# Pipelining the FFN chunks across half-batch steps, with attention output moved to the query/key banks and the engine orders rearranged to match

A Trainium2 kernel in raw Bass, reviewed for correctness before it was run.

## The reference

~~~python
import numpy as np
import jax
import jax.numpy as jnp
def _softmax(x, axis=-1):
    return jax.nn.softmax(x, axis=axis)
def _gelu(x):
    return jax.nn.gelu(x, approximate=True)
def _silu(x):
    return jax.nn.silu(x)
def _sigmoid(x):
    return jax.nn.sigmoid(x)
def _layernorm(x, axis=-1, eps=1e-05):
    m = jnp.mean(x, axis=axis, keepdims=True)
    v = jnp.var(x, axis=axis, keepdims=True)
    return (x - m) / jnp.sqrt(v + eps)
def _scatter_add(tgt, idx, src, axis=0):
    return tgt.at[idx].add(src)
def _segment_sum(src, seg, n):
    return jax.ops.segment_sum(src, seg, n)
kernel_name = 'mk_prb_d1_jaxref_r4_2f3741'
def setup_inputs(seed: int=0):
    np.random.seed(seed)
    _w = jnp.asarray
    def _L0_attn_setup():
        import jax, jax.numpy as jnp
        import numpy as np
        B, N, C, H = (8, 1024, 256, 16)
        D = C // H
        EPS = 1e-12
        def _l2norm(x):
            n = jnp.sqrt(jnp.sum(x * x, axis=-1, keepdims=True))
            return x / jnp.maximum(n, EPS)
        key = jax.random.key(seed)
        ks = jax.random.split(key, 5)
        return {'x': jax.random.normal(ks[0], (B, N, C), dtype=jnp.float32), 'qkv_w': jax.random.normal(ks[1], (C, 3 * C), dtype=jnp.float32) * 0.02, 'qkv_b': jax.random.normal(ks[2], (3 * C,), dtype=jnp.float32) * 0.02, 'proj_w': jax.random.normal(ks[3], (C, C), dtype=jnp.float32) * 0.02, 'proj_b': jax.random.normal(ks[4], (C,), dtype=jnp.float32) * 0.02}
    _L0_attn_in = _L0_attn_setup()
    def _L0_ffn_setup():
        import jax, jax.numpy as jnp
        import numpy as np
        HIDDEN = 256
        INTER = 1024
        key = jax.random.key(seed)
        k1, k2, k3, k4, k5 = jax.random.split(key, 5)
        hidden_states = jax.random.normal(k1, (4, 512, HIDDEN), dtype=jnp.float32)
        W1 = jax.random.normal(k2, (HIDDEN, INTER), dtype=jnp.float32) * (1.0 / np.sqrt(HIDDEN))
        b1 = jax.random.normal(k3, (INTER,), dtype=jnp.float32) * 0.02
        W2 = jax.random.normal(k4, (INTER, HIDDEN), dtype=jnp.float32) * (1.0 / np.sqrt(INTER))
        b2 = jax.random.normal(k5, (HIDDEN,), dtype=jnp.float32) * 0.02
        return {'hidden_states': hidden_states, 'W1': W1, 'b1': b1, 'W2': W2, 'b2': b2}
    _L0_ffn_in = _L0_ffn_setup()
    _d = {'L0_attn_x': _L0_attn_in['x'], 'L0_attn_qkv_w': _L0_attn_in['qkv_w'], 'L0_attn_qkv_b': _L0_attn_in['qkv_b'], 'L0_attn_proj_w': _L0_attn_in['proj_w'], 'L0_attn_proj_b': _L0_attn_in['proj_b'], 'L0_ffn_W1': _L0_ffn_in['W1'], 'L0_ffn_b1': _L0_ffn_in['b1'], 'L0_ffn_W2': _L0_ffn_in['W2'], 'L0_ffn_b2': _L0_ffn_in['b2']}
    _x0 = _d['L0_attn_x']
    _d['L0_attn_x'] = jax.random.normal(jax.random.fold_in(jax.random.key(seed), 1), (8, 1024, 256), dtype=_x0.dtype)
    del _x0
    return _d
def reference(L0_attn_x, L0_attn_qkv_w, L0_attn_qkv_b, L0_attn_proj_w, L0_attn_proj_b, L0_ffn_W1, L0_ffn_b1, L0_ffn_W2, L0_ffn_b2):
    def _L0_attn_ref(x, qkv_w, qkv_b, proj_w, proj_b):
        import jax, jax.numpy as jnp
        import numpy as np
        B, N, C, H = (8, 1024, 256, 16)
        D = C // H
        EPS = 1e-12
        def _l2norm(x):
            n = jnp.sqrt(jnp.sum(x * x, axis=-1, keepdims=True))
            return x / jnp.maximum(n, EPS)
        b, n, c = x.shape
        qkv = (x @ qkv_w + qkv_b).reshape(b, n, 3, H, D)
        qkv = jnp.transpose(qkv, (2, 0, 3, 1, 4))
        q, k, v = (qkv[0], qkv[1], qkv[2])
        q = _l2norm(q)
        k = _l2norm(k)
        kv = jnp.einsum('bhnd,bhne->bhde', k, v)
        out = jnp.einsum('bhnd,bhde->bhne', q, kv)
        out = jnp.transpose(out, (0, 2, 1, 3)).reshape(b, n, c)
        return out @ proj_w + proj_b
    def _L0_ffn_ref(hidden_states, W1, b1, W2, b2):
        import jax, jax.numpy as jnp
        import numpy as np
        HIDDEN = 256
        INTER = 1024
        h = jax.nn.relu(jnp.einsum('bsh,hi->bsi', hidden_states, W1) + b1)
        return jnp.einsum('bsi,ih->bsh', h, W2) + b2
    x = L0_attn_x
    xn = _layernorm(x, axis=-1)
    x = x + _L0_attn_ref(xn, L0_attn_qkv_w, L0_attn_qkv_b, L0_attn_proj_w, L0_attn_proj_b) + _L0_ffn_ref(xn, L0_ffn_W1, L0_ffn_b1, L0_ffn_W2, L0_ffn_b2)
    return x
_drawn_inputs = setup_inputs
def setup_inputs(seed=0):
    import zlib
    import numpy as np
    out = dict(_drawn_inputs(seed))
    spreads = {}
    factors = {'L0_attn_proj_b': 6.418, 'L0_ffn_b1': 8.0, 'L0_ffn_b2': 6.418}
    for name, (base, spread) in spreads.items():
        noise = np.random.default_rng([zlib.crc32(name.encode()), seed]).standard_normal(out[name].shape)
        drawn = base * np.exp(spread * noise) if base else spread * noise
        out[name] = jnp.asarray(drawn.astype(out[name].dtype))
    for name, factor in factors.items():
        out[name] = (out[name] * factor).astype(out[name].dtype)
    return out
~~~

## The kernel before

This version passed the check below.

Parts that the change does not touch are left out, as marked.

~~~python
from contextlib import ExitStack
import numpy as np
import concourse.bass as bass
import concourse.mybir as mybir
F32, F32R = mybir.dt.float32, mybir.dt.float32r
ACT = mybir.ActivationFunctionType
ALU = mybir.AluOpType
AXIS = mybir.AxisListType
P = 128
BATCHES, TOKENS, C = 8, 1024, 256
HEADS = 16
D = C // HEADS
INTER = 1024
HALF = TOKENS // 2
TILES = HALF // P
PAIR = 2
PAIRS = TILES // PAIR
KC = C // P
JC = INTER // P
LN_EPS = 1e-5
NORM_EPS = 1e-12
RING = 4
PARTS = JC // 2
AHEAD = 2
BLOCK = 32
GROUPS = P // BLOCK
MOVES = GROUPS * GROUPS
def build(nc, x, qkv_w, qkv_b, proj_w, proj_b, w1, b1, w2, b2, out):
# ... lines 29 to 31 left out
    with ctx:
        def sb(name, shape, dtype=F32):
            return ctx.enter_context(nc.sbuf_tensor(name, shape, dtype))
        def bank(name):
            return ctx.enter_context(nc.psum_tensor(name, [P, 512], F32))
        def sem(name):
            return ctx.enter_context(nc.semaphore(name))
# ... lines 39 to 76 left out
        unread = sb("unread", [P, 1])
        w2_raw = sb("w2_raw", [P, JC, C])
        wvp_raw = sb("wvp_raw", [P, 2, KC, C])
        bias_ffn, ones_f32 = k_sum, bv_ks[:, 0, :]
        wqk_raw = qk[:, 0:KC, :]
        w1_raw = y_sb[:].rearrange("p u t c -> p (u t c)").rearrange("p (k n) -> p k n", k=KC)
        wv_raw, proj_raw = wvp_raw[:, 0], wvp_raw[:, 1]
        w_bank = [bank(f"w_bank{k}") for k in range(2)]
        v_bank = [bank(f"v_bank{k}") for k in range(2)]
        o_bank = [bank(f"o_bank{k}") for k in range(2)]
        g_bank = bank("g_bank")
        kv_bank = bank("kv_bank")
        ks_all = g_bank[:, 0:C]
        first_banks = [o_bank, [g_bank, kv_bank]]
        kv_raw = kv_bank[:].rearrange("p (g w n) -> p g w n", g=KC, w=2)
        x_loaded = [sem(f"x_loaded{u}") for u in range(2)]
# ... lines 93 to 109 left out
        xT_hi_done, xT_lo_done = sem("xT_hi_done"), sem("xT_lo_done")
        qk_ready, qk_biased, qk_sq_done, qk_ss_done = (sem(f"qk_{n}") for n in ("ready", "biased", "sq_done", "ss_done"))
        qk_v_done, qk_sd_done, qk_y0_done, qk_e1_done, qk_e2_done, qk_rn_done = (
            sem(f"qk_{n}_done") for n in ("v", "sd", "y0", "e1", "e2", "rn"))
        k_done, q_done = sem("k_done"), sem("q_done")
        k_hi_done, k_lo_done, k_sum_step = (sem(n) for n in ("k_hi_done", "k_lo_done", "k_sum_step"))
        ks_hi_done, ks_done = sem("ks_hi_done"), sem("ks_done")
# ... lines 117 to 120 left out
        y_ready = sem("y_ready")
        y_done = sem("y_done")
        g_hi_done, g_lo_done, kv_ready, bv_ks_done = (sem(n) for n in ("g_hi_done", "g_lo_done", "kv_ready", "bv_ks_done"))
        kv_biased, kv_sum_done, kv_masked, kv_hi_done, kv_done = (
            sem(n) for n in ("kv_biased", "kv_sum_done", "kv_masked", "kv_hi_done", "kv_done"))
        m_ready, m_hi_done, m_lo_done = sem("m_ready"), sem("m_hi_done"), sem("m_lo_done")
        o_ready, o_done = sem("o_ready"), sem("o_done")
        def wait(eng, semaphore, count):
            if not (isinstance(count, int) and count <= 0):
                eng.wait_ge(semaphore, count)
        def by_tile(columns):
# ... lines 132 to 134 left out
        def all_batches(eng, body, written_out=1):
            body(0, False)
            with eng.Fori(1, BATCHES - written_out) as b:
                body(b, False)
            for b in range(BATCHES - written_out, BATCHES):
                body(b, b == BATCHES - 1)
        block = ctx.enter_context(nc.Block())
        @block.sync
        def _(sp):
# ... lines 144 to 161 left out
            def load_y(b, u):
                if isinstance(b, int) and b == 0:
                    sp.wait_ge(w1_ready, PARTS)
                wait(sp, stored[u], 16 * b)
# ... lines 166 to 176 left out
            load_x(3, 1)
            def body(b, last):
                for u in range(2):
                    s = 2 * b + u
                    wait(sp, q_transposed, s + 1)
                    move(q_blocks, qT_lo[:, u].bitcast(F32), q_moved)
                    if u == 0:
                        load_y(b, 0)
                        load_y(b, 1)
                    if not last:
                        if not isinstance(b, int) or b < BATCHES - 2:
                            load_x(s + 4, u)
                        wait(sp, x_transposed, s + 1)
                        move(x_blocks, xT_raw[:], x_moved)
                pieces = 2 if last else 1
                tiles = TILES // pieces
                for u in range(2):
                    for n in range(pieces):
                        wait(sp, o_done, 4 * b + 2 * u + 2 // pieces * (n + 1))
                        sp.dma_start(out_halves[2 * b + u][:, n * tiles * C:(n + 1) * tiles * C],
                                     y_sb[:, u, n * tiles:(n + 1) * tiles, :].rearrange("p t c -> p (t c)")
                                     ).then_inc(stored[u], 16)
            all_batches(sp, body, 2)
            for u in range(2):
                sp.wait_ge(stored[u], 16 * (BATCHES + 1))
        @block.gpsimd
        def _(pool):
# ... lines 204 to 208 left out
            def add_bias(b, u):
                wait(pool, y_loaded[u], 16 * (b + 1))
                nc.gpsimd.tensor_tensor(y_sb[:, u], y_sb[:, u],
                                        bias_out[:].unsqueeze(1).to_broadcast([P, TILES, C]),
                                        ALU.add).then_inc(y_set, 1)
            def split_k(s):
                wait(pool, k_hi_done, s + 1)
# ... lines 216 to 218 left out
            def sum_k(s, u):
                k = qk[:, :, C:2 * C]
                wait(pool, k_done, s + 1)
                if u == 0:
                    nc.gpsimd.tensor_tensor(k_sum[:], k[:, 0], k[:, 1], ALU.add).then_inc(k_sum_step, 2)
                    rest = range(2, TILES)
                else:
                    rest = range(TILES)
                for t in rest:
                    wait(pool, k_sum_step, TILES * s + t)
                    nc.gpsimd.tensor_tensor(k_sum[:], k_sum[:], k[:, t], ALU.add).then_inc(k_sum_step, 1)
            def split_k_sum(b):
                wait(pool, kv_ready, b)
                wait(pool, ks_hi_done, b + 1)
                nc.gpsimd.tensor_tensor(ks_lo[:], k_sum[:], ks_hi[:].bitcast(F32),
                                        ALU.subtract).then_inc(ks_done, 1)
            def qT_low(s, u):
                wait(pool, qT_hi_done, KC * (s + 1))
                half = (slice(None), u)
# ... lines 238 to 266 left out
                                        ALU.subtract).then_inc(w2_ready, 1)
            split_xn(0, 0)
            pool.wait_ge(bias_o_loaded, 32)
            nc.gpsimd.tensor_tensor(bias_out[:], bias_out[:], bias_ffn[:], ALU.add).then_inc(bias_out_ready, 1)
            pool.wait_ge(bias_out_ready, 1)
            def body(b, last):
                first = isinstance(b, int) and b == 0
                for u in range(2):
                    s = 2 * b + u
                    split_k(s)
                    sum_k(s, u)
                    if u == 1:
                        split_k_sum(b)
                    if first and u == 0:
                        split_xn(1, 1)
                    qT_low(s, u)
                    add_bias(b, u)
                    if first and u == 0:
                        pool.wait_ge(wvp_loaded, 32)
                        nc.gpsimd.tensor_copy(wv_hi[:], wv_raw).then_inc(wvp_hi_ready, 1)
                        nc.gpsimd.tensor_copy(proj_hi[:], proj_raw).then_inc(wvp_hi_ready, 1)
                        pool.wait_ge(wvp_hi_ready, 2)
                        nc.gpsimd.tensor_tensor(wv_lo[:], wv_raw, wv_hi[:].bitcast(F32),
                                                ALU.subtract).then_inc(wvp_ready, 1)
                        nc.gpsimd.tensor_tensor(proj_lo[:], proj_raw, proj_hi[:].bitcast(F32),
                                                ALU.subtract).then_inc(wvp_ready, 1)
                    if not last:
                        split_xn(s + 2, u)
            all_batches(pool, body)
        @block.scalar
        def _(act):
            def copy(to, what):
                return nc.scalar.activation(to, what, ACT.Copy)
            def ln_sqrt(s):
                wait(act, ln_v_done, s + 1)
                nc.scalar.activation(ln_sd[:], ln_v[:], ACT.Sqrt).then_inc(ln_sd_done, 1)
            def xn_high(s, u):
                wait(act, xn_done, s + 1)
                wait(act, g_done, s - 1)
                copy(xn_hi[:, u], xn[:]).then_inc(xn_hi_done, 1)
            def k_sum_high(b):
                wait(act, k_sum_step, 2 * TILES * (b + 1))
                wait(act, kv_ready, b)
                copy(ks_hi[:], k_sum[:]).then_inc(ks_hi_done, 1)
# ... lines 311 to 314 left out
            def xT_high(s, u):
                wait(act, x_moved, 16 * MOVES * (s - 1))
                for k in range(KC):
                    copy(xT_hi[:, u, k, :], xT_raw[:, k, :]).then_inc(xT_hi_done, 1)
            def qk_square(s, t):
                wait(act, qk_biased, TILES * s + t + 1)
                wait(act, qk_ss_done, TILES * s + t - 1)
                nc.scalar.activation(qk_sq[:, t % 2, :], qk[:, t, :], ACT.Square).then_inc(qk_sq_done, 1)
            def qk_sqrt(s):
                wait(act, qk_v_done, s + 1)
                nc.scalar.activation(qk_sd[:], qk_v[:], ACT.Sqrt).then_inc(qk_sd_done, 1)
            def k_high(s):
                wait(act, k_done, s + 1)
                wait(act, g_done, s)
                copy(k_hi[:], qk[:, :, C:2 * C]).then_inc(k_hi_done, 1)
            def h_chunk(s, j):
                wait(act, h_ready, JC * s + j + 1)
                nc.scalar.activation(h_hi[:, j % RING, :], w_bank[j % 2][:], ACT.Relu, bias=bias_h[:, j:j + 1])
                nc.scalar.activation(w_bank[j % 2][:], w_bank[j % 2][:], ACT.Relu,
                                     bias=bias_h[:, j:j + 1]).then_inc(h_done, 1)
            def qT_high(s, u):
                wait(act, q_moved, 16 * MOVES * (s + 1))
                for k in range(KC):
# ... lines 338 to 361 left out
                cols = (slice(None), slice(None), slice(part * 2 * P, (part + 1) * 2 * P))
                copy(w1_hi[cols], w1_raw[cols]).then_inc(w1_hi_ready, 1)
            ln_sqrt(1)
            qk_square(0, 0)
            qk_square(0, 1)
            act.wait_ge(w2_loaded, 16)
            for part in range(PARTS):
                rows = (slice(None), slice(part * 2, (part + 1) * 2))
                copy(w2_hi[rows], w2_raw[rows]).then_inc(w2_hi_ready, 1)
                if part < 2:
                    qk_square(0, part + 2)
            xn_high(0, 0)
            act.wait_ge(bias_h_loaded, 16)
            act.wait_ge(bias_v_loaded, 16)
            qk_sqrt(0)
            def body(b, last):
                first = isinstance(b, int) and b == 0
                for u in range(2):
                    s = 2 * b + u
                    h_chunk(s, 0)
                    h_chunk(s, 1)
                    if first and u == 0:
                        xT_high_first(1, 1)
                    k_high(s)
                    h_chunk(s, 2)
                    if first and u == 0:
                        xn_high(1, 1)
                    h_chunk(s, 3)
                    if u == 1:
                        k_sum_high(b)
                    h_chunk(s, 4)
                    if not last:
                        ln_sqrt(s + 2)
                    qT_high(s, u)
                    if u == 1:
                        g_high(b)
                    h_chunk(s, 5)
                    ahead = not (last and u == 1)
                    if ahead:
                        qk_square(s + 1, 0)
                    if not last:
                        xn_high(s + 2, u)
                    h_chunk(s, 6)
                    if ahead:
                        qk_square(s + 1, 1)
                    if u == 1:
                        scale_k_sum(b)
                    h_chunk(s, 7)
                    if ahead:
                        qk_square(s + 1, 2)
                        qk_square(s + 1, 3)
                    if u == 1:
                        m_high(b)
                    if ahead:
                        qk_sqrt(s + 1)
                    if not last:
                        xT_high(s + 2, u)
            all_batches(act, body)
        @block.vector
        def _(dve):
            def less(to, whole, high):
                return nc.vector.tensor_tensor(to, whole, high.bitcast(F32), ALU.subtract)
            def rsqrt(s, v, sd, y0, e, to, sd_done, y0_done, e1_done, e2_done, to_done):
                wait(dve, sd_done, s + 1)
                nc.vector.reciprocal(y0, sd).then_inc(y0_done, 1)
                wait(dve, y0_done, s + 1)
                nc.vector.tensor_tensor(e, v, y0, ALU.mult).then_inc(e1_done, 1)
                wait(dve, e1_done, s + 1)
                nc.vector.scalar_tensor_tensor(e, e, -0.5, y0, ALU.mult, ALU.mult).then_inc(e2_done, 1)
                wait(dve, e2_done, s + 1)
                nc.vector.scalar_tensor_tensor(to, e, 1.5, y0, ALU.add, ALU.mult).then_inc(to_done, 1)
                wait(dve, to_done, s + 1)
            def variance(s, b, u):
                first = isinstance(s, int) and s == 0
                if first:
                    wait(dve, x_first_loaded, 16)
                else:
                    wait(dve, x_loaded[u], 16 * (b + 1))
                for t in range(TILES):
                    if first and t == TILES // 2:
                        wait(dve, x_loaded[0], 16)
                    done = nc.vector.bn_stats(ln_parts[:, t, :], x_sb[:, u, t, :])
                done.then_inc(ln_parts_done, 1)
                wait(dve, ln_parts_done, s + 1)
                even, odd = ln_parts[:, :, 0:3], ln_parts[:, :, 3:6]
                nc.vector.tensor_tensor(ln_sum[:], even[:, :, 1], odd[:, :, 1], ALU.add)
                nc.vector.tensor_tensor(ln_dif[:], even[:, :, 1], odd[:, :, 1], ALU.subtract)
                nc.vector.tensor_tensor(ln_m2[:], even[:, :, 2], odd[:, :, 2], ALU.add).then_inc(ln_sums_done, 1)
                wait(dve, ln_sums_done, s + 1)
                nc.vector.tensor_scalar(ln_mean[:], ln_sum[:], 0.5, None, ALU.mult)
                nc.vector.tensor_scalar(ln_m2[:], ln_m2[:], 1.0 / C, LN_EPS, ALU.mult, ALU.add)
                nc.vector.scalar_tensor_tensor(ln_dif[:], ln_dif[:], 0.25, ln_dif[:], ALU.mult,
                                               ALU.mult).then_inc(ln_terms_done, 1)
                wait(dve, ln_terms_done, s + 1)
                nc.vector.tensor_tensor(ln_v[:], ln_m2[:], ln_dif[:], ALU.add).then_inc(ln_v_done, 1)
                wait(dve, ln_v_done, s + 1)
            def normalise(s, u):
                rsqrt(s, ln_v[:], ln_sd[:], ln_y0[:], ln_e[:], ln_rstd[:],
                      ln_sd_done, ln_y0_done, ln_e1_done, ln_e2_done, ln_rstd_done)
                if isinstance(s, int) and s <= 2:
                    wait(dve, xT_ready, KC * s)
                else:
                    wait(dve, x_transposed, s - 2)
                wait(dve, xn_split_done, s)
                for t in range(TILES):
                    done = nc.vector.tensor_scalar(xn[:, t, :], x_sb[:, u, t, :], ln_mean[:, t:t + 1],
                                                   ln_rstd[:, t:t + 1], ALU.subtract, ALU.mult)
                done.then_inc(xn_done, 1)
            def transpose_blocks(to, token_major, done):
                for a in range(PAIRS):
                    pair = token_major[:, a * PAIR:(a + 1) * PAIR, :].rearrange("p b (k j c) -> p b k j c", k=KC, c=BLOCK)
                    last = nc.vector.transpose(to[:, :, :, a].rearrange("p j k c b -> p b k j c"), pair)
                last.then_inc(done, 1)
            def transpose_x(s):
                wait(dve, xn_done, s + 1)
                wait(dve, x_moved, 16 * MOVES * (s - 2))
                transpose_blocks(x_blocks, xn[:], x_transposed)
            def transpose_q(s):
                wait(dve, q_done, s + 1)
                wait(dve, q_moved, 16 * MOVES * s)
                transpose_blocks(q_blocks, qk[:, :, 0:C], q_transposed)
            def xT_low_first(s, u):
                for k in range(KC):
                    wait(dve, xT_hi_done, KC * s + k + 1)
                    less(by_tile(xT_lo[:, u, k, :]), in_pairs(first_banks[u][k][:]),
                         by_tile(xT_hi[:, u, k, :])).then_inc(xT_lo_done, 1)
            def xT_low(s, u):
                for k in range(KC):
                    wait(dve, xT_hi_done, KC * s + k + 1)
                    less(xT_lo[:, u, k, :], xT_raw[:, k, :], xT_hi[:, u, k, :]).then_inc(xT_lo_done, 1)
            def add_qk_bias(s, t):
                if t == 0:
                    wait(dve, q_transposed, s)
                    wait(dve, k_lo_done, s)
                    wait(dve, k_sum_step, TILES * s)
                wait(dve, qk_ready, TILES * s + t + 1)
                nc.vector.tensor_tensor(qk[:, t, :], v_bank[t % 2][:], bias_qk[:], ALU.add).then_inc(qk_biased, 1)
            def sum_squares(s, t):
                wait(dve, qk_sq_done, TILES * s + t + 1)
                nc.vector.tensor_reduce(qk_v[:, t, :], qk_sq[:, t % 2, :].rearrange("p (h d) -> p h d", d=D),
                                        AXIS.X, ALU.add).then_inc(qk_ss_done, 1)
            def bound(s):
                wait(dve, qk_ss_done, TILES * (s + 1))
                nc.vector.tensor_scalar(qk_v[:], qk_v[:], NORM_EPS * NORM_EPS, None, ALU.max).then_inc(qk_v_done, 1)
            def norms(s):
                wait(dve, qk_v_done, s + 1)
                rsqrt(s, qk_v[:], qk_sd[:], qk_y0[:], qk_e[:], qk_rn[:],
                      qk_sd_done, qk_y0_done, qk_e1_done, qk_e2_done, qk_rn_done)
            def divide(n, done):
                part = qk[:, :, n * C:(n + 1) * C].rearrange("p t (h d) -> p t h d", d=D)
                by = qk_rn[:, :, n * HEADS:(n + 1) * HEADS].unsqueeze(3).to_broadcast([P, TILES, HEADS, D])
                nc.vector.tensor_tensor(part, part, by, ALU.mult).then_inc(done, 1)
            def h_low(s, j):
                wait(dve, h_done, JC * s + j + 1)
                less(h_lo[:, j % RING, :], w_bank[j % 2][:], h_hi[:, j % RING, :]).then_inc(h_lo_done, 1)
            def g_low(b):
                wait(dve, g_hi_done, b + 1)
                less(g_lo, g_bank[:].rearrange("p (k n) -> p k n", k=KC), g_hi).then_inc(g_lo_done, 1)
            def mask_kv(b):
                wait(dve, bv_ks_done, b + 1)
                nc.vector.tensor_tensor(kv[:], kv_raw[:, :, 0, :], bv_ks[:], ALU.add).then_inc(kv_biased, 1)
                wait(dve, kv_biased, b + 1)
                nc.vector.tensor_tensor(kv[:], kv_raw[:, :, 1, :], kv[:], ALU.add).then_inc(kv_sum_done, 1)
                wait(dve, kv_sum_done, b + 1)
                nc.vector.tensor_tensor(kv[:], kv[:], head_mask[:], ALU.mult).then_inc(kv_masked, 1)
                wait(dve, kv_masked, b + 1)
                nc.vector.tensor_copy(kv_hi[:], kv[:]).then_inc(kv_hi_done, 1)
                wait(dve, kv_hi_done, b + 1)
                less(kv_lo[:], kv[:], kv_hi[:]).then_inc(kv_done, 1)
            def m_low(b):
                wait(dve, m_hi_done, b + 1)
                less(m_lo[:], g_bank[:].rearrange("p (k n) -> p k n", k=KC), m_hi[:]).then_inc(m_lo_done, 1)
            def add_ffn(b, n):
                wait(dve, y_ready, 2 * b + n + 1)
                wait(dve, y_set, 2 * b + 1)
                tiles = y_sb[:, 0, 2 * n:2 * n + 2, :].rearrange("p t c -> p (t c)")
                nc.vector.tensor_tensor(tiles, o_bank[n][:], tiles, ALU.add).then_inc(y_done, 1)
            def add_attention(b, n):
                u, pair = n // 2, n % 2
                wait(dve, o_ready, 4 * b + n + 1)
                if u == 0:
                    wait(dve, y_done, 2 * b + n + 1)
                else:
                    wait(dve, y_set, 2 * b + 2)
                y = y_sb[:, u, 2 * pair:2 * pair + 2, :].rearrange("p t c -> p (t c)")
                nc.vector.tensor_tensor(y, (o_bank if u else w_bank)[pair][:], y, ALU.add).then_inc(o_done, 1)
            variance(0, 0, 0)
            normalise(0, 0)
            dve.wait_ge(wqk_hi_ready, 1)
            less(wqk_lo[:], wqk_raw, wqk_hi[:]).then_inc(wqk_ready, 1)
            xT_low_first(0, 0)
            variance(1, 0, 1)
            dve.wait_ge(bias_qk_loaded, 16)
            for t in range(TILES):
                add_qk_bias(0, t)
                if t:
                    sum_squares(0, t - 1)
            sum_squares(0, TILES - 1)
            bound(0)
            normalise(1, 1)
            def body(b, last):
                first = isinstance(b, int) and b == 0
                for u in range(2):
                    s = 2 * b + u
                    ahead = not (last and u == 1)
                    if first or u == 1:
                        norms(s)
                        divide(1, k_done)
                    h_low(s, 0)
                    if first and u == 0:
                        xT_low_first(1, 1)
                    elif ahead:
                        xT_low(s + 1, 1 - u)
                    h_low(s, 1)
                    divide(0, q_done)
                    h_low(s, 2)
                    transpose_q(s)
                    h_low(s, 3)
                    if ahead:
                        add_qk_bias(s + 1, 0)
                    if not last:
                        variance(s + 2, b + 1, u)
                    h_low(s, 4)
                    if ahead:
                        sum_squares(s + 1, 0)
                    if not last:
                        normalise(s + 2, u)
                    if u == 1:
                        g_low(b)
                    if not last:
                        transpose_x(s + 2)
                    h_low(s, 5)
                    if ahead:
                        add_qk_bias(s + 1, 1)
                        sum_squares(s + 1, 1)
                    h_low(s, 6)
                    if u == 1:
                        mask_kv(b)
                    if ahead:
                        add_qk_bias(s + 1, 2)
                        sum_squares(s + 1, 2)
                    h_low(s, 7)
                    if ahead:
                        add_qk_bias(s + 1, 3)
                        sum_squares(s + 1, 3)
                        bound(s + 1)
                    if u == 1:
                        m_low(b)
                        add_attention(b, 0)
                        add_attention(b, 1)
                        if not last:
                            norms(s + 1)
                            divide(1, k_done)
                        add_attention(b, 2)
                        add_attention(b, 3)
                    else:
                        add_ffn(b, 0)
                        add_ffn(b, 1)
            all_batches(dve, body)
        @block.tensor
        def _(pe):
            def product(to, left, right, first=True, last=True, shared=False):
                nc.tensor.matmul(to, left[0], right[0], start=first, stop=False, skip_group_check=shared)
                nc.tensor.matmul(to, left[0], right[1], start=False, stop=False, skip_group_check=shared)
                return nc.tensor.matmul(to, left[1], right[0], start=False, stop=last, skip_group_check=shared)
            def tile(t):
                return slice(t * P, (t + 1) * P)
            def of_tile(columns, t):
                first = t // PAIR * P * PAIR + t % PAIR
                return columns[:, first:(t // PAIR + 1) * P * PAIR:PAIR]
            def transpose_x(s, u):
                wait(pe, xn_done, s + 1)
                for k in range(KC):
                    for t in range(TILES):
                        done = nc.tensor.transpose(first_banks[u][k][:, tile(t)], xn[:, t, k * P:(k + 1) * P], ident[:])
                    done.then_inc(xT_ready, 1)
            def query_key(s, u, t):
                if t == 0:
                    wait(pe, xT_hi_done, KC * (s + 1))
                    wait(pe, xT_lo_done, KC * (s + 1))
                wait(pe, qk_biased, TILES * s + t - 1)
                for k in range(KC):
                    done = product(v_bank[t % 2][:],
                                   (of_tile(xT_hi[:, u, k, :], t), of_tile(xT_lo[:, u, k, :], t)),
                                   (wqk_hi[:, k, :], wqk_lo[:, k, :]), k == 0, k == KC - 1)
                done.then_inc(qk_ready, 1)
            def ffn_up(s, batch, u, j):
                if j < 2 and u == 0:
                    wait(pe, o_done, 4 * batch - 3 + j)
                if isinstance(s, int) and s == 0:
                    wait(pe, w1_ready, j // 2 + 1)
                wait(pe, h_lo_done, JC * s + j - 1)
                for k in range(KC):
                    done = product(w_bank[j % 2][:],
                                   (w1_hi[:, k, tile(j)], w1_lo[:, k, tile(j)]),
                                   (xT_hi[:, u, k, :], xT_lo[:, u, k, :]), k == 0, k == KC - 1)
                done.then_inc(h_ready, 1)
            def ffn_down(s, batch, u, j):
                if j == 0:
                    if u == 0:
                        wait(pe, o_done, 4 * batch)
                    else:
                        wait(pe, y_done, 2 * batch + 2)
                if isinstance(s, int) and s == 0:
                    wait(pe, w2_ready, j // 2 + 1)
                wait(pe, h_lo_done, JC * s + j + 1)
                r = j % RING
                for t in range(TILES):
                    to = o_bank[t // 2][:, (t % 2) * C:(t % 2 + 1) * C]
                    done = product(to, (of_tile(h_hi[:, r, :], t), of_tile(h_lo[:, r, :], t)),
                                   (w2_hi[:, j, :], w2_lo[:, j, :]),
                                   j == 0 and t % 2 == 0, j == JC - 1 and u == 0, shared=True)
                    if j == JC - 1 and u == 0 and t % 2:
                        done.then_inc(y_ready, 1)
            def gather(s, b, u):
                wait(pe, xn_split_done, s + 1)
                wait(pe, k_hi_done, s + 1)
                wait(pe, k_lo_done, s + 1)
                if u == 0:
                    wait(pe, m_lo_done, b)
                if isinstance(s, int) and s == 0:
                    wait(pe, xT_lo_done, 2 * KC)
                for t in range(TILES):
                    for k in range(KC):
# ... lines 686 to 690 left out
            def key_value(b):
                wait(pe, ks_done, b + 1)
                wait(pe, g_lo_done, b + 1)
                wait(pe, kv_sum_done, b)
                nc.tensor.matmul(ks_all, ones[:], ks_hi[:], start=True, stop=False)
                nc.tensor.matmul(ks_all, ones[:], ks_lo[:], start=False, stop=True)
                for g in range(KC):
                    heads = slice(g * P, (g + 1) * P)
                    for k in range(KC):
                        nc.tensor.matmul(kv_raw[:, g, :, :], wv_hi[:, k, heads], g_parts[:, k, :, heads],
                                         start=g == 0 and k == 0, stop=False, skip_group_check=True)
                        done = nc.tensor.matmul(kv_raw[:, g, 0, :], wv_lo[:, k, heads], g_hi[:, k, heads],
                                                start=False, stop=g == KC - 1 and k == KC - 1, skip_group_check=True)
                done.then_inc(kv_ready, 1)
            def project(b):
                wait(pe, kv_done, b + 1)
                for g in range(KC):
                    done = product(g_bank[:, g * C:(g + 1) * C], (kv_hi[:, g, :], kv_lo[:, g, :]),
                                   (proj_hi[:, g, :], proj_lo[:, g, :]))
                done.then_inc(m_ready, 1)
            def attend(b):
                wait(pe, m_lo_done, b + 1)
                wait(pe, qT_lo_done, 2 * b + 1)
                for t in range(2 * TILES):
                    second = t >= TILES
                    if t == TILES:
                        wait(pe, qT_lo_done, 2 * b + 2)
                    u = 1 if second else 0
                    bank_of = (o_bank if second else w_bank)[t % TILES // 2]
                    for g in range(KC):
                        done = product(bank_of[:, (t % 2) * C:(t % 2 + 1) * C],
                                       (of_tile(qT_hi[:, u, g, :], t % TILES), of_tile(qT_lo[:, u, g, :], t % TILES)),
                                       (m_hi[:, g, :], m_lo[:, g, :]),
                                       g == 0 and not second, g == KC - 1, shared=second)
                    if t % 2:
                        done.then_inc(o_ready, 1)
            def keep_warm(count):
                for _ in range(count):
                    nc.tensor.matmul(kv_bank[:, 0:P], ident[:], ident[:], start=True, stop=True)
            pe.wait_ge(const_set, 4)
            keep_warm(17)
            transpose_x(0, 0)
            keep_warm(7)
            pe.wait_ge(wqk_ready, 1)
            for t in range(TILES):
                query_key(0, 0, t)
            def body(b, last):
                first = isinstance(b, int) and b == 0
                for u in range(2):
                    s = 2 * b + u
                    ahead = not (last and u == 1)
                    for j in range(AHEAD):
                        ffn_up(s, b, u, j)
                    if first and u == 0:
                        transpose_x(1, 1)
                    for j in range(JC):
                        if j + AHEAD < JC:
                            ffn_up(s, b, u, j + AHEAD)
                        ffn_down(s, b, u, j)
                        if j == 1 and ahead:
                            query_key(s + 1, 1 - u, 0)
                        if j == 2:
                            gather(s, b, u)
                        if j in (3, 4, 5) and ahead:
                            query_key(s + 1, 1 - u, j - 2)
                        if j == 4 and u == 1:
                            if first:
                                pe.wait_ge(wvp_ready, 2)
                                pe.wait_ge(ones_ready, 1)
                            key_value(b)
                        if j == 6 and u == 1:
                            project(b)
                attend(b)
            all_batches(pe, body)
INPUTS = {"L0_attn_x": "x", "L0_attn_qkv_w": "qkv_w", "L0_attn_qkv_b": "qkv_b", "L0_attn_proj_w": "proj_w",
          "L0_attn_proj_b": "proj_b", "L0_ffn_W1": "w1", "L0_ffn_b1": "b1", "L0_ffn_W2": "w2", "L0_ffn_b2": "b2"}
def kernel(**inputs):
    import concourse.bacc as bacc
    from concourse.bass_utils import run_bass_kernel_spmd
    nc = bacc.Bacc("TRN2", target_bir_lowering=False, num_devices=1)
    arrays, tensors = {}, {}
    for name, short in INPUTS.items():
        arrays[short] = np.ascontiguousarray(inputs[name])
        tensors[short] = nc.dram_tensor(short, arrays[short].shape, mybir.dt.from_np(arrays[short].dtype),
                                        kind="ExternalInput").ap()
    tensors["out"] = nc.dram_tensor("out", arrays["x"].shape, F32, kind="ExternalOutput").ap()
# ... lines 777 to 779 left out
~~~

## The change

The change keeps the tensor engine fed across step boundaries. The first two FFN-up chunks of the next half-batch are issued during chunks 6 and 7 of the current one, and the matching ReLU and low-part work moves with them. The `w_bank` pair is therefore busy at the end of a batch, so the first half of `attend` accumulates in `v_bank`. New waits on `qk_biased` and `o_done` guard that sharing. The opening, the Pool order and the placement of squares, norms and masks are rearranged so that no engine idles at the seam.

~~~diff
--- before.py
+++ after.py
@@ -278,9 +278,8 @@
                     if u == 1:
                         split_k_sum(b)
                     if first and u == 0:
                         split_xn(1, 1)
-                    qT_low(s, u)
                     add_bias(b, u)
                     if first and u == 0:
                         pool.wait_ge(wvp_loaded, 32)
                         nc.gpsimd.tensor_copy(wv_hi[:], wv_raw).then_inc(wvp_hi_ready, 1)
@@ -291,8 +290,9 @@
                         nc.gpsimd.tensor_tensor(proj_lo[:], proj_raw, proj_hi[:].bitcast(F32),
                                                 ALU.subtract).then_inc(wvp_ready, 1)
                     if not last:
                         split_xn(s + 2, u)
+                    qT_low(s, u)
             all_batches(pool, body)
         @block.scalar
         def _(act):
             def copy(to, what):
@@ -373,48 +373,56 @@
             xn_high(0, 0)
             act.wait_ge(bias_h_loaded, 16)
             act.wait_ge(bias_v_loaded, 16)
             qk_sqrt(0)
+            h_chunk(0, 0)
+            h_chunk(0, 1)
             def body(b, last):
                 first = isinstance(b, int) and b == 0
                 for u in range(2):
                     s = 2 * b + u
-                    h_chunk(s, 0)
-                    h_chunk(s, 1)
-                    if first and u == 0:
+                    opening = first and u == 0
+                    ahead = not (last and u == 1)
+                    if opening:
+                        k_high(s)
+                    h_chunk(s, 2)
+                    if not opening:
+                        k_high(s)
+                    h_chunk(s, 3)
+                    if opening:
                         xT_high_first(1, 1)
-                    k_high(s)
-                    h_chunk(s, 2)
-                    if first and u == 0:
                         xn_high(1, 1)
-                    h_chunk(s, 3)
+                    elif ahead:
+                        qk_square(s + 1, 0)
                     if u == 1:
                         k_sum_high(b)
                     h_chunk(s, 4)
                     if not last:
                         ln_sqrt(s + 2)
-                    qT_high(s, u)
                     if u == 1:
                         g_high(b)
-                    h_chunk(s, 5)
-                    ahead = not (last and u == 1)
-                    if ahead:
-                        qk_square(s + 1, 0)
                     if not last:
                         xn_high(s + 2, u)
+                    h_chunk(s, 5)
+                    if ahead:
+                        if opening:
+                            qk_square(s + 1, 0)
+                        qk_square(s + 1, 1)
                     h_chunk(s, 6)
+                    qT_high(s, u)
                     if ahead:
-                        qk_square(s + 1, 1)
+                        qk_square(s + 1, 2)
                     if u == 1:
                         scale_k_sum(b)
                     h_chunk(s, 7)
                     if ahead:
-                        qk_square(s + 1, 2)
                         qk_square(s + 1, 3)
+                        h_chunk(s + 1, 0)
+                        qk_sqrt(s + 1)
                     if u == 1:
                         m_high(b)
                     if ahead:
-                        qk_sqrt(s + 1)
+                        h_chunk(s + 1, 1)
                     if not last:
                         xT_high(s + 2, u)
             all_batches(act, body)
         @block.vector
@@ -543,71 +551,83 @@
                     wait(dve, y_done, 2 * b + n + 1)
                 else:
                     wait(dve, y_set, 2 * b + 2)
                 y = y_sb[:, u, 2 * pair:2 * pair + 2, :].rearrange("p t c -> p (t c)")
-                nc.vector.tensor_tensor(y, (o_bank if u else w_bank)[pair][:], y, ALU.add).then_inc(o_done, 1)
+                nc.vector.tensor_tensor(y, (o_bank if u else v_bank)[pair][:], y, ALU.add).then_inc(o_done, 1)
             variance(0, 0, 0)
             normalise(0, 0)
             dve.wait_ge(wqk_hi_ready, 1)
             less(wqk_lo[:], wqk_raw, wqk_hi[:]).then_inc(wqk_ready, 1)
             xT_low_first(0, 0)
-            variance(1, 0, 1)
             dve.wait_ge(bias_qk_loaded, 16)
             for t in range(TILES):
                 add_qk_bias(0, t)
                 if t:
                     sum_squares(0, t - 1)
             sum_squares(0, TILES - 1)
             bound(0)
+            variance(1, 0, 1)
+            norms(0)
+            divide(1, k_done)
             normalise(1, 1)
+            h_low(0, 0)
+            h_low(0, 1)
             def body(b, last):
                 first = isinstance(b, int) and b == 0
                 for u in range(2):
                     s = 2 * b + u
+                    opening = first and u == 0
                     ahead = not (last and u == 1)
-                    if first or u == 1:
+                    if u == 1:
                         norms(s)
                         divide(1, k_done)
-                    h_low(s, 0)
-                    if first and u == 0:
+                    if ahead and not opening:
+                        xT_low(s + 1, 1 - u)
+                    h_low(s, 2)
+                    divide(0, q_done)
+                    transpose_q(s)
+                    h_low(s, 3)
+                    if opening:
                         xT_low_first(1, 1)
                     elif ahead:
-                        xT_low(s + 1, 1 - u)
-                    h_low(s, 1)
-                    divide(0, q_done)
-                    h_low(s, 2)
-                    transpose_q(s)
-                    h_low(s, 3)
-                    if ahead:
                         add_qk_bias(s + 1, 0)
                     if not last:
                         variance(s + 2, b + 1, u)
                     h_low(s, 4)
-                    if ahead:
+                    if ahead and not opening:
                         sum_squares(s + 1, 0)
                     if not last:
                         normalise(s + 2, u)
                     if u == 1:
                         g_low(b)
                     if not last:
                         transpose_x(s + 2)
                     h_low(s, 5)
+                    if opening:
+                        add_qk_bias(s + 1, 0)
                     if ahead:
                         add_qk_bias(s + 1, 1)
+                    if opening:
+                        sum_squares(s + 1, 0)
+                    if ahead:
                         sum_squares(s + 1, 1)
                     h_low(s, 6)
-                    if u == 1:
-                        mask_kv(b)
                     if ahead:
                         add_qk_bias(s + 1, 2)
                         sum_squares(s + 1, 2)
                     h_low(s, 7)
+                    if u == 1:
+                        mask_kv(b)
                     if ahead:
                         add_qk_bias(s + 1, 3)
                         sum_squares(s + 1, 3)
                         bound(s + 1)
+                        h_low(s + 1, 0)
                     if u == 1:
                         m_low(b)
+                    if ahead:
+                        h_low(s + 1, 1)
+                    if u == 1:
                         add_attention(b, 0)
                         add_attention(b, 1)
                         if not last:
                             norms(s + 1)
@@ -634,9 +654,11 @@
                 for k in range(KC):
                     for t in range(TILES):
                         done = nc.tensor.transpose(first_banks[u][k][:, tile(t)], xn[:, t, k * P:(k + 1) * P], ident[:])
                     done.then_inc(xT_ready, 1)
-            def query_key(s, u, t):
+            def query_key(s, u, t, batch=0):
+                if t < 2 and u == 1:
+                    wait(pe, o_done, 4 * batch - 3 + t)
                 if t == 0:
                     wait(pe, xT_hi_done, KC * (s + 1))
                     wait(pe, xT_lo_done, KC * (s + 1))
                 wait(pe, qk_biased, TILES * s + t - 1)
@@ -644,11 +666,9 @@
                     done = product(v_bank[t % 2][:],
                                    (of_tile(xT_hi[:, u, k, :], t), of_tile(xT_lo[:, u, k, :], t)),
                                    (wqk_hi[:, k, :], wqk_lo[:, k, :]), k == 0, k == KC - 1)
                 done.then_inc(qk_ready, 1)
-            def ffn_up(s, batch, u, j):
-                if j < 2 and u == 0:
-                    wait(pe, o_done, 4 * batch - 3 + j)
+            def ffn_up(s, u, j):
                 if isinstance(s, int) and s == 0:
                     wait(pe, w1_ready, j // 2 + 1)
                 wait(pe, h_lo_done, JC * s + j - 1)
                 for k in range(KC):
@@ -656,18 +676,18 @@
                                    (w1_hi[:, k, tile(j)], w1_lo[:, k, tile(j)]),
                                    (xT_hi[:, u, k, :], xT_lo[:, u, k, :]), k == 0, k == KC - 1)
                 done.then_inc(h_ready, 1)
             def ffn_down(s, batch, u, j):
-                if j == 0:
-                    if u == 0:
-                        wait(pe, o_done, 4 * batch)
-                    else:
-                        wait(pe, y_done, 2 * batch + 2)
                 if isinstance(s, int) and s == 0:
                     wait(pe, w2_ready, j // 2 + 1)
                 wait(pe, h_lo_done, JC * s + j + 1)
                 r = j % RING
                 for t in range(TILES):
+                    if j == 0 and t % 2 == 0:
+                        if u == 0:
+                            wait(pe, o_done, 4 * batch - 1 + t // 2)
+                        else:
+                            wait(pe, y_done, 2 * batch + 1 + t // 2)
                     to = o_bank[t // 2][:, (t % 2) * C:(t % 2 + 1) * C]
                     done = product(to, (of_tile(h_hi[:, r, :], t), of_tile(h_lo[:, r, :], t)),
                                    (w2_hi[:, j, :], w2_lo[:, j, :]),
                                    j == 0 and t % 2 == 0, j == JC - 1 and u == 0, shared=True)
@@ -710,14 +730,16 @@
                 done.then_inc(m_ready, 1)
             def attend(b):
                 wait(pe, m_lo_done, b + 1)
                 wait(pe, qT_lo_done, 2 * b + 1)
+                if not (isinstance(b, int) and b == BATCHES - 1):
+                    wait(pe, qk_biased, TILES * (2 * b + 3))
                 for t in range(2 * TILES):
                     second = t >= TILES
                     if t == TILES:
                         wait(pe, qT_lo_done, 2 * b + 2)
                     u = 1 if second else 0
-                    bank_of = (o_bank if second else w_bank)[t % TILES // 2]
+                    bank_of = (o_bank if second else v_bank)[t % TILES // 2]
                     for g in range(KC):
                         done = product(bank_of[:, (t % 2) * C:(t % 2 + 1) * C],
                                        (of_tile(qT_hi[:, u, g, :], t % TILES), of_tile(qT_lo[:, u, g, :], t % TILES)),
                                        (m_hi[:, g, :], m_lo[:, g, :]),
@@ -733,27 +755,39 @@
             keep_warm(7)
             pe.wait_ge(wqk_ready, 1)
             for t in range(TILES):
                 query_key(0, 0, t)
+            for j in range(AHEAD):
+                ffn_up(0, 0, j)
             def body(b, last):
                 first = isinstance(b, int) and b == 0
                 for u in range(2):
                     s = 2 * b + u
+                    opening = first and u == 0
                     ahead = not (last and u == 1)
-                    for j in range(AHEAD):
-                        ffn_up(s, b, u, j)
-                    if first and u == 0:
-                        transpose_x(1, 1)
                     for j in range(JC):
                         if j + AHEAD < JC:
-                            ffn_up(s, b, u, j + AHEAD)
+                            ffn_up(s, u, j + AHEAD)
+                        elif ahead:
+                            ffn_up(s + 1, 1 - u, j + AHEAD - JC)
                         ffn_down(s, b, u, j)
-                        if j == 1 and ahead:
-                            query_key(s + 1, 1 - u, 0)
-                        if j == 2:
+                        if j == 1 and opening:
+                            transpose_x(1, 1)
+                        if j == 1 and ahead and not opening:
+                            query_key(s + 1, 1 - u, 0, b)
+                        if j == (3 if opening else 2):
                             gather(s, b, u)
-                        if j in (3, 4, 5) and ahead:
-                            query_key(s + 1, 1 - u, j - 2)
+                        if j == 3 and not opening and ahead:
+                            query_key(s + 1, 1 - u, 1, b)
+                        if j == 4 and opening:
+                            query_key(s + 1, 1 - u, 0, b)
+                            query_key(s + 1, 1 - u, 1, b)
+                        if j == 4 and not opening and ahead:
+                            query_key(s + 1, 1 - u, 2, b)
+                        if j == 5 and opening:
+                            query_key(s + 1, 1 - u, 2, b)
+                        if j == 5 and ahead:
+                            query_key(s + 1, 1 - u, 3, b)
                         if j == 4 and u == 1:
                             if first:
                                 pe.wait_ge(wvp_ready, 2)
                                 pe.wait_ge(ones_ready, 1)
~~~

## The check

The check is the build for the chip, then a run in the instruction-level simulator with its race detector on. The run must end, and the outputs must be finite and agree with the reference within bounds. The ways it can end:

A. it passes
B. a data race: two accesses to the same memory (SBUF, PSUM or DRAM) that nothing orders, a PSUM bank conflict among them
C. a semaphore race: a wait that different increments can meet, or an increment or clear that is not ordered with a wait and can change what the wait sees
D. deadlock or hang: instructions wait on each other for ever, whether the build finds the cycle, the simulator stops, or the run times out
E. NaN or inf turns up in an output or on the way
F. wrong values: finite, but they differ from the reference by more than the check allows
G. a read of memory that was never written or still holds another tile's data, or an access out of bounds
H. the build refuses the kernel: no space, an operand or instruction that the hardware rules do not allow, or a check of the builder such as low-precision accumulation
I. the chip stops the program with an error

## The review, before the run

**Steady-state PSUM**
- `w_bank`: `ffn_up(s + 1, ·, 0)` waits for `h_lo_done >= 8(s+1) - 1`, which is `h_low(s, 6)`. Chunk 1 waits for `h_low(s, 7)`. `attend` no longer writes these banks, so dropping the `o_done` wait is safe.
- `v_bank`, entering `attend`: `wait(pe, qk_biased, TILES * (2 * b + 3))` covers all four bias adds of step 2b+2. In the last batch, the step-15 bias adds precede DVE's later `h_low` work, for which PE has already waited.
- `v_bank`, leaving `attend`: `query_key` with u=1 in batch b+1 waits for `o_done` 4b+1 and 4b+2. These are the two `add_attention` reads of the two banks.
- `o_bank`: the split waits are 4b-1 and 4b for u=0, and 2b+1 and 2b+2 for u=1. Each names the reader of the bank about to be restarted.

**h ring**
- `h_chunk(s+1, 0)` follows `ffn_up(s+1, 0)`, which PE issues after `ffn_down(s, 5)`. Slot 0 was last read by `ffn_down(s, 4)`.
- Slot 1 is safe by the same argument, one chunk later.

**xT operands**
- `query_key(s+1, ·, 0)` precedes the early `ffn_up` in PE order and waits for both xT parts.

**Opening transposes**
- `transpose_x(1, 1)` moves to j=1 and `gather` to j=3. `gather` still waits for `xT_lo_done` at 2·KC before it reuses `g_bank`.

**Pool**
- `qT_low` now follows `split_xn(s + 2, u)`. ACT produces that `xn_hi` before chunk 5 and `qT_hi` after chunk 6, so the orders agree.

**Prologue, ACT against DVE: the least trusted place**

The DVE prologue changed its order. `variance(1, 0, 1)` used to run right after `xT_low_first(0, 0)`, before any `add_qk_bias`. It now runs after the whole bias/sum-of-squares loop and `bound(0)`.

The ACT prologue just above the edited hunk is unchanged:

`ln_sqrt(1)`
`qk_square(0, 0)`
`qk_square(0, 1)`

With numbers:
1. `ln_sqrt(1)` executes `wait(act, ln_v_done, s + 1)`, so it needs `ln_v_done >= 2`. Only `variance` increments that semaphore, once per call. After `variance(0, 0, 0)` it stands at 1, and the second increment comes from `variance(1, 0, 1)`.
2. DVE runs `add_qk_bias(0, 0)` and `add_qk_bias(0, 1)`, then `sum_squares(0, 0)`, which waits for `qk_sq_done >= 1`.
3. Only `qk_square` on ACT increments `qk_sq_done`. The first such call, `qk_square(0, 0)`, sits behind `ln_sqrt(1)`.

ACT waits for `variance(1)`, which DVE has placed behind `sum_squares(0, 0)`. DVE waits for `qk_square(0, 0)`, which ACT has placed behind `ln_sqrt(1)`. The PSUM page of the Trainium skill says the ScalarE and VectorE queues are strict FIFO, so neither engine can step over its blocked wait. No third engine increments either semaphore.

Before the change the orders agreed: `variance(1)` came first on DVE and `ln_sqrt(1)` came first on ACT.

The other engines then stall in turn. PE can finish the four `query_key(0, 0, t)`, because `qk_biased` reaches 2. It can also issue `ffn_up(0, 0, 0)` and `ffn_up(0, 0, 1)`. It then stops in `ffn_up(0, 0, 2)` on `h_lo_done >= 1`, since DVE never reaches `h_low(0, 0)`. `w_bank` is disjoint from `first_banks` and `v_bank`, so no conflict is reported before the stall.

Shapes, dtypes and the instruction set are unchanged, so the build has no new operand to refuse. The numerics are the same arithmetic in another order of issue. No output is reached in any case.

Chances: A 2%, B 1%, C 1%, D 94%, E 0.5%, F 0.5%, G 0.5%, H 0.5%, I 0%.

Forecast: D

## The result

The version deadlocked.

~~~text
DeadlockException: Deadlock detected!
simulate(): machine quiescent with 39 timeline(s) still parked — deadlock:
  core 0 I-1077: parked on SemWait { wait: SyncWait { sync_type: semaphore, id: 146, ant_name: Some("qk_sq_done"), wait_mode: sem_ge_imm, wait_value: Some(1), wait_reg: None }, receive_overhead_ns: 7 }
  core 0 I-1079: parked on DeviceAcquire { device: Engine { engine: DVE, component: WAIT_STAGE }, role: OTHER, parts: DeviceParts { mask: 65535, mode: 0 } }
  core 0 I-1081: parked on DeviceAcquire { device: Engine { engine: DVE, component: WAIT_STAGE }, role: OTHER, parts: DeviceParts { mask: 65535, mode: 0 } }
  core 0 I-1083: parked on DeviceAcquire { device: Engine { engine: DVE, component: WAIT_STAGE }, role: OTHER, parts: DeviceParts { mask: 65535, mode: 0 } }
  core 0 I-1085: parked on DeviceAcquire { device: Engine { engine: DVE, component: WAIT_STAGE }, role: OTHER, parts: DeviceParts { mask: 65535, mode: 0 } }
  core 0 I-1087: parked on DeviceAcquire { device: Engine { engine: DVE, component: WAIT_STAGE }, role: OTHER, parts: DeviceParts { mask: 65535, mode: 0 } }
  core 0 I-1089: parked on DeviceAcquire { device: Engine { engine: DVE, component: WAIT_STAGE }, role: OTHER, parts: DeviceParts { mask: 65535, mode: 0 } }
  core 0 I-1091: parked on DeviceAcquire { device: Engine { engine: DVE, component: WAIT_STAGE }, role: OTHER, parts: DeviceParts { mask: 65535, mode: 0 } }
  core 0 I-1092: parked on DeviceAcquire { device: Engine { engine: DVE, component: WAIT_STAGE }, role: OTHER, parts: DeviceParts { mask: 65535, mode: 0 } }
  core 0 I-1097: parked on DeviceAcquire { device: Engine { engine: DVE, component: ISSUE_QUEUE }, role: OTHER, parts: DeviceParts { mask: 65535, mode: 0 } }
  core 0 I-1862: parked on DeviceAcquire { device: Engine { engine: PE, component: WAIT_STAGE }, role: OTHER, parts: DeviceParts { mask: 65535, mode: 0 } }
  core 0 I-1862: parked on SemWait { wait: SyncWait { sync_type: semaphore, id: 168, ant_name: Some("h_lo_done"), wait_mode: sem_ge_imm, wait_value: Some(1), wait_reg: None }, receive_overhead_ns: 29 }
  core 0 I-1863: parked on DeviceAcquire { device: Engine { engine: PE, component: WAIT_STAGE }, role: OTHER, parts: DeviceParts { mask: 65535, mode: 0 } }
  core 0 I-1864: parked on DeviceAcquire { device: Engine { engine: PE, component: WAIT_STAGE }, role: OTHER, parts: DeviceParts { mask: 65535, mode: 0 } }
  core 0 I-1865: parked on DeviceAcquire { device: Engine { engine: PE, component: WAIT_STAGE }, role: OTHER, parts: DeviceParts {
~~~

## The repair

A later version passed the same check. Against the failing version:

~~~diff
--- before.py
+++ after.py
@@ -355,31 +355,31 @@
             ln_sqrt(0)
             act.wait_ge(wqk_loaded, 16)
             copy(wqk_hi[:], wqk_raw).then_inc(wqk_hi_ready, 1)
             copy(ones[:], ones_f32).then_inc(ones_ready, 1)
             xT_high_first(0, 0)
             act.wait_ge(w1_loaded, 16)
             for part in range(PARTS):
                 cols = (slice(None), slice(None), slice(part * 2 * P, (part + 1) * 2 * P))
                 copy(w1_hi[cols], w1_raw[cols]).then_inc(w1_hi_ready, 1)
-            ln_sqrt(1)
             qk_square(0, 0)
             qk_square(0, 1)
             act.wait_ge(w2_loaded, 16)
             for part in range(PARTS):
                 rows = (slice(None), slice(part * 2, (part + 1) * 2))
                 copy(w2_hi[rows], w2_raw[rows]).then_inc(w2_hi_ready, 1)
                 if part < 2:
                     qk_square(0, part + 2)
             xn_high(0, 0)
             act.wait_ge(bias_h_loaded, 16)
             act.wait_ge(bias_v_loaded, 16)
             qk_sqrt(0)
+            ln_sqrt(1)
             h_chunk(0, 0)
             h_chunk(0, 1)
             def body(b, last):
                 first = isinstance(b, int) and b == 0
                 for u in range(2):
                     s = 2 * b + u
                     opening = first and u == 0
                     ahead = not (last and u == 1)
                     if opening:
~~~

## Which parts matter

Each of these was run through the same check:

- only the part of the repair at lines 364 to 364 (from `ln_sqrt(1)`) of the failing version: deadlocked, as before
- only the part of the repair at lines 377 to 377 (from `h_chunk(0, 0)`) of the failing version: deadlocked, as before

## Why

**The fault.** Two prologues now disagree about order. In the ACT prologue, in lines which the change leaves as they were, the calls stand in this order:

`ln_sqrt(1)`
`qk_square(0, 0)`
`qk_square(0, 1)`

In the DVE prologue the change moves `variance(1, 0, 1)` from just after `xT_low_first(0, 0)` to after the loop of `add_qk_bias` and `sum_squares` and after `bound(0)`.

**Order of events.**
1. DVE finishes `variance(0, 0, 0)`, which brings `ln_v_done` to 1. It goes on through `normalise(0, 0)` and `xT_low_first(0, 0)`.
2. DVE issues `add_qk_bias(0, 0)` and `add_qk_bias(0, 1)`, then `sum_squares(0, 0)`. That executes `wait(dve, qk_sq_done, TILES * s + t + 1)`, which is `qk_sq_done >= 1`. `variance(1, 0, 1)` stands further down the DVE code.
3. ACT reaches `ln_sqrt(1)`, which executes `wait(act, ln_v_done, s + 1)`, that is `ln_v_done >= 2`. `qk_square(0, 0)`, whose increment would bring `qk_sq_done` to 1, stands below it in the ACT code.

DVE waits for an increment that ACT holds behind `ln_sqrt(1)`. ACT waits for an increment that DVE holds behind `sum_squares(0, 0)`.

The tool's first row is a wait on `qk_sq_done` with value 1, followed by DVE entries queued for the engine's wait stage and one for its issue queue. The PE row waits on `h_lo_done` with value 1. The first such wait in PE code order is `ffn_up(0, 0, 2)`, since `JC * s + j - 1` is 1. `h_low(0, 0)` is behind the stuck DVE instruction, so PE is a victim and not part of the cycle.

In the earlier version `variance(1, 0, 1)` came before the bias loop, so both engines treated the second variance first.

**The repair.** It deletes `ln_sqrt(1)` above the squares and adds it after `qk_sqrt(0)`. ACT then does the four squares, `qk_sqrt(0)`, and `ln_sqrt(1)`. DVE does the sums, `bound(0)`, `variance(1, 0, 1)`, `norms(0)`, and `normalise(1, 1)`. Among these calls, no wait's producer now stands behind that wait. No wait is removed or weakened, so this cures the cycle.

Both halves are needed, as the runs of parts show. Their messages are not printed, so what follows is read from the code.
- Adding only the later call leaves the early `ln_sqrt(1)` in place, with the same cycle.
- Deleting only the early call leaves no `ln_sqrt(1)`. `normalise(1, 1)` then waits for `ln_sd_done >= 2`, with one increment from `ln_sqrt(0)`. `h_low(0, 0)` follows `normalise(1, 1)` on DVE, `ffn_up(0, 0, 2)` on PE needs `h_low(0, 0)`, and `h_chunk(0, 2)` on ACT needs that chunk. `ln_sqrt(2)` comes later still on ACT.

The repair leaves untouched the move of `attend` to `v_bank`, the new `o_done` and `qk_biased` waits, the early `ffn_up` chunks and the Pool order. The later version passes with them.

**Not settled.** The printed message stops before any ACT row, so the ACT half of the cycle rests on code order and on the repair. Moving `variance(1, 0, 1)` back before the bias loop should also break this cycle; not run.

## On a chip

The program would hang on a chip too, because the PSUM page of the Trainium skill says the ScalarE and VectorE queues are strict FIFO, and the hang-debugging page names an unsatisfiable set of semaphore waits as a cause of hangs. No run on a chip is shown.

## The review in hindsight

The review named the fault and the case. The deciding step was to read the moved `variance(1, 0, 1)` against ACT lines that the change does not edit: "Only `qk_square` on ACT increments `qk_sq_done`. The first such call, `qk_square(0, 0)`, sits behind `ln_sqrt(1)`." It put numbers on both waits, `ln_v_done >= 2` and `qk_sq_done >= 1`, and compared with the earlier order.

The tool confirms the DVE wait at value 1. It also confirms the prediction that PE stops with `h_lo_done >= 1`.

One small flaw: "No third engine increments either semaphore" was stated outright although parts of the Pool and ACT code are left out. The shown code supports it only for the shown lines; the deadlock agrees with it.

## What to carry to other kernels

When a change moves a call in one engine's straight-line prologue, list every semaphore that the moved call increments and find its waiters on the other engines, in code the change does not touch as well. Then take every wait that the moved call now sits behind and check that none of them needs an increment which comes after one of those waiters, directly or through a third engine; an in-order engine cannot step over a blocked wait. When a call is moved to cure such a cycle, the old place must be emptied and the new one filled: here either half alone still deadlocked.
